# A change to a kernel

A Trainium2 kernel in Tile for eight cores. Each change is traced through the code before it is run; then its result is given, and at the end why.

## The inputs

From the reference program:

~~~python
kernel_name = 'mk_sandwich_d1_jaxref_r8_5de0bf'
~~~

The reference program's inputs, by name, type and shape, before any split over the cores:

~~~text
L0_attn_x: bfloat16 [4, 1024, 128]
L0_attn_ln_g: bfloat16 [128]
L0_attn_ln_b: bfloat16 [128]
L0_attn_wq: bfloat16 [128, 1024]
L0_attn_bq: bfloat16 [1024]
L0_attn_wk: bfloat16 [128, 1024]
L0_attn_bk: bfloat16 [1024]
L0_attn_wv: bfloat16 [128, 1024]
L0_attn_bv: bfloat16 [1024]
L0_attn_w0: bfloat16 [1024, 128]
L0_attn_b0: bfloat16 [128]
L0_ffn_router_w: bfloat16 [8, 128]
L0_ffn_lora_down: bfloat16 [8, 16, 128]
L0_ffn_lora_up: bfloat16 [8, 128, 16]
~~~

## The kernel

This version passes the check below.

~~~python
import concourse.bass as bass
import concourse.tile as tile
from concourse import mybir
from concourse.dve_ops import TENSOR_TENSOR_REDUCE_ADD_MIN
from concourse.kernels.custom_comms.operand import get_peer_info
from concourse.libnrt import PhysicalAddress
from concourse.replica_groups import logical_to_physical_core_id
BF = mybir.dt.bfloat16
F32 = mybir.dt.float32
U32 = mybir.dt.uint32
ALU = mybir.AluOpType
ACT = mybir.ActivationFunctionType
X = mybir.AxisListType.X
ET = mybir.EngineType
GROUPS = [list(range(8))]
EPS = 1e-5
NB = 8
NS = 5
NT = 2
ORDER = (4, 0, 1, 5, 2, 3, 6, 7)
def input_shard_spec():
    return {
        "L0_attn_x": (("core_a", "core_b"), None, None),
        "L0_attn_wq": (None, "hbm"),
        "L0_attn_wk": (None, "hbm"),
        "L0_attn_wv": (None, "hbm"),
        "L0_attn_bq": ("hbm",),
        "L0_attn_bk": ("hbm",),
    }
def _peer(arm, rank):
    phys = logical_to_physical_core_id(arm.logical - arm.logical % 8 + rank, arm.node_id_4)
    info = get_peer_info(arm.pa, PhysicalAddress.from_phys(phys, node_id=arm.node_id_4))
    return info.peer_pid, info.peer_routing_id, info.peer_dma_mask
def _engines_between(arm, src, dst):
    base = arm.logical - arm.logical % 8
    a, b = (PhysicalAddress.from_phys(logical_to_physical_core_id(base + r, arm.node_id_4), node_id=arm.node_id_4)
            for r in (src, dst))
    return bin(get_peer_info(a, b).peer_dma_mask).count("1")
class Bank(float):
    pass
class Clock:
    def __init__(self):
        self.pe = self.dve = self.act = self.pool = 0.0
        self.s = [0.0] * NS
        self.si = 0
        self.tp = [0.0] * NT
        self.ti = 0
        self.o = 0.0
    def misc(self, until):
        self.s[self.si] = until
        self.si = (self.si + 1) % NS
    def on(self, eng, ns, after=0.0):
        t = max(getattr(self, eng), self.pe, after) + ns
        setattr(self, eng, t)
        return t
def kernel(tc, ins, outs):
    nc = tc.nc
    x_d, out_d = ins["L0_attn_x"], outs[0]
    half_v = nc.vector.snap(nc.vector.partition_id() % 2)
    def col(d):
        return d[:].rearrange("(c p) -> p c", p=128)
    import contextlib
    es = contextlib.ExitStack()
    with es:
        cp = es.enter_context(tc.sbuf_pool(name="const", bufs=1))
        wp = es.enter_context(tc.sbuf_pool(name="work", bufs=2))
        jp = es.enter_context(tc.sbuf_pool(name="junkp", bufs=4))
        ptp = es.enter_context(tc.sbuf_pool(name="pt", bufs=6))
        ps_s = es.enter_context(tc.psum_pool(name="ps_s", bufs=NS))
        ps_t = es.enter_context(tc.psum_pool(name="ps_t", bufs=NT))
        ps_o = es.enter_context(tc.psum_pool(name="ps_o", bufs=1))
        snd = [cp.tile([128, 2, 128], BF, name=f"snd{t}") for t in range(4)]
        rcv = [cp.tile([128, 128], BF, name=f"rcv{t}") for t in range(4)]
        gb = [cp.tile([128, 8, 128], BF, name=f"gb{t}") for t in range(4)]
        weffs = cp.tile([128, 128], BF, name="weffs")
        weffr = cp.tile([128, 2, 128], BF, name="weffr")
        x_sb = cp.tile([128, NB, 128], BF, name="x_sb")
        xv = x_d[0].rearrange("(t p h) e -> p t (h e)", h=2, p=128)
        wq = cp.tile([128, 512], BF, name="wq")
        wk = cp.tile([128, 512], BF, name="wk")
        wv = cp.tile([128, 512], BF, name="wv")
        small = cp.tile([128, 18], BF, name="small")
        w0 = cp.tile([128, 8, 128], BF, name="w0")
        b0b = cp.tile([128, 128], BF, name="b0b")
        x_own = cp.tile([128, 4, 128], BF, name="x_own")
        rw = cp.tile([8, 128], BF, name="rw")
        ld = cp.tile([128, 128], BF, name="ld")
        lu = cp.tile([128, 8, 16], BF, name="lu")
        nc.scalar.preload_act_table_set("natural_log_exp_and_others")
        nc.sync.dma_start(out=x_sb[:, 4:8].rearrange("p (t h) e -> p t (h e)", h=2), in_=xv[:, 2:4])
        nc.sync.dma_start(out=wq[:], in_=ins["L0_attn_wq"][:, :])
        nc.scalar.dma_start(out=small[:, 0:1], in_=col(ins["L0_attn_ln_g"]))
        nc.scalar.dma_start(out=small[:, 1:2], in_=col(ins["L0_attn_ln_b"]))
        nc.sync.dma_start(out=wk[:], in_=ins["L0_attn_wk"][:, :])
        nc.sync.dma_start(out=x_sb[:, 0:4].rearrange("p (t h) e -> p t (h e)", h=2), in_=xv[:, 0:2])
        nc.scalar.dma_start(out=small[:, 2:6], in_=col(ins["L0_attn_bq"]))
        nc.scalar.dma_start(out=small[:, 6:10], in_=col(ins["L0_attn_bk"]))
        nc.sync.dma_start(out=wv[:], in_=ins["L0_attn_wv"][:, :])
        ident = cp.tile([128, 128], BF, name="ident")
        mask = cp.tile([128, 1024], BF, name="mask")
        maskT = cp.tile([128, 128], BF, name="maskT")
        emask = cp.tile([128, 8], F32, name="emask")
        epst = cp.tile([128, 2], F32, name="epst")
        qT = cp.tile([128, 4, 1024], BF, name="qT")
        kT = cp.tile([128, 4, 1024], BF, name="kT")
        qab = cp.tile([128, 8, 1024], BF, name="qab")
        kab = cp.tile([128, 8, 1024], BF, name="kab")
        va = cp.tile([128, NB, 8, 65], BF, name="va")
        smallf = cp.tile([128, 10], F32, name="smallf")
        nc.vector.memset(mask[:, 512:1024], 0.0)
        nc.vector.memset(ident[:], 0.0)
        nc.vector.memset(epst[:, 0:1], EPS)
        nc.vector.memset(epst[:, 1:2], EPS * EPS)
        mhalf = cp.tile([128, 4], F32, name="mhalf")
        nc.vector.memset(mhalf[:], -0.5)
        nc.vector.memset(mask[:, 0:512], 0.0)
        zrow = cp.tile([8, 1024], BF, name="zrow")
        nc.vector.memset(maskT[:], 0.0)
        nc.gpsimd.affine_select(out=ident[:], in_=ident[:], compare_op=ALU.not_equal, fill=1.0,
                                base=0, pattern=[[-1, 128]], channel_multiplier=1)
        nc.gpsimd.affine_select(out=mask[:, 0:128], in_=mask[:, 0:128], compare_op=ALU.is_ge, fill=-1e30,
                                base=0, pattern=[[1, 128]], channel_multiplier=-1)
        nc.gpsimd.affine_select(out=maskT[:], in_=maskT[:], compare_op=ALU.is_ge, fill=-1e30,
                                base=0, pattern=[[-1, 128]], channel_multiplier=1)
        nc.gpsimd.memset(va[:, :, :, 64:65], 1.0)
        nc.gpsimd.memset(emask[:], 1.0)
        nc.gpsimd.affine_select(out=emask[:], in_=emask[:], compare_op=ALU.is_ge, fill=0.0,
                                base=0, pattern=[[-16, 8]], channel_multiplier=1)
        nc.gpsimd.affine_select(out=emask[:], in_=emask[:], compare_op=ALU.is_ge, fill=0.0,
                                base=15, pattern=[[16, 8]], channel_multiplier=-1)
        nc.gpsimd.tensor_copy(out=smallf[:, 0:2], in_=small[:, 0:2])
        nc.gpsimd.tensor_copy(out=smallf[:, 2:10], in_=small[:, 2:10])
        nmbs = [cp.tile([128, 2, 128], BF, name=f"nmb{k}") for k in range(3)]
        for t in nmbs:
            nc.gpsimd.memset(t[:].rearrange("p h c -> p (h c)").bitcast(U32), 0)
        nc.gpsimd.memset(kab[64:128].rearrange("p c n -> p (c n)").bitcast(U32), 0x3F803F80)
        nc.gpsimd.memset(qab[64:128].rearrange("p c n -> p (c n)").bitcast(U32), 0)
        mv = cp.tile([128, NB, 2], F32, name="mv")
        lnv = cp.tile([128, NB], F32, name="lnv")
        rs = cp.tile([128, NB], F32, name="rs")
        zn = cp.tile([128, NB, 128], BF, name="zn")
        xnT = cp.tile([128, NB * 128], BF, name="xnT")
        xhb = cp.tile([128, 4, 128], F32, name="xhb")
        mvo = cp.tile([128, 4, 2], F32, name="mvo")
        xc = cp.tile([128, 4, 128], F32, name="xc")
        own = cp.tile([128, 4, 128], F32, name="own")
        w0o = cp.tile([128, 4, 128], BF, name="w0o")
        weff = cp.tile([128, 128], BF, name="weff")
        rwT = cp.tile([128, 8], BF, name="rwT")
        luT = cp.tile([128, 128], BF, name="luT")
        coll = es.enter_context(tc.collective(replica_groups=GROUPS, sems=9,
                                              shared_outs=[r[:] for r in rcv] + [g[:] for g in gb] + [weffr[:]]))
        es.enter_context(tc.manual_schedule(engines={ET.PE, ET.Activation, ET.DVE}))
        warm = ps_t.tile([128, 512], F32, name="warm", tag="tp")
        for _ in range(11):
            nc.tensor.matmul(warm[:], lhsT=mask[:, 512:640], rhs=mask[:, 512:1024], start=True, stop=True)
        def ln_stats(hh):
            ts = range(hh * 4, hh * 4 + 4)
            sts = []
            for t in ts:
                st = wp.tile([128, 6], F32, name="st", bufs=4)
                nc.vector.bn_stats(out=st[:], in_=x_sb[:, t])
                sts.append(st)
            for t, st in zip(ts, sts):
                nc.vector.bn_aggr(out=mv[:, t], in_=st[:])
            tsl = slice(hh * 4, hh * 4 + 4)
            nc.scalar.activation(out=lnv[:, tsl], in_=mv[:, tsl, 1], func=ACT.Ln, bias=epst[:, 1:2], scale=1.0 + EPS)
            nc.scalar.activation(out=rs[:, tsl], in_=lnv[:, tsl], func=ACT.Exp, scale=-0.5)
        warm2 = ps_o.tile([128, 512], F32, name="warm2", tag="op")
        def spin(n):
            nc.tensor.matmul(warm2[:, 0:n], lhsT=mask[:, 512:640], rhs=mask[:, 512:512 + n], start=True, stop=True)
        def ln_apply(hh):
            pT = ps_s.tile([128, 4, 128], BF, name="pT", tag="s")
            if hh == 0:
                for _ in range(5):
                    spin(512)
            for t in range(hh * 4, hh * 4 + 4):
                nc.vector.tensor_scalar(out=zn[:, t], in0=x_sb[:, t], scalar1=mv[:, t, 0:1], scalar2=rs[:, t:t + 1],
                                        op0=ALU.subtract, op1=ALU.mult)
                nc.tensor.transpose(pT[:, t - hh * 4], zn[:, t], ident[:])
                spin(192)
            if hh == 1:
                spin(512)
                spin(512)
            nc.scalar.activation(out=xnT[:, hh * 512:(hh + 1) * 512].rearrange("e (t p h) -> e t h p", t=2, h=2),
                                 in_=pT[:].rearrange("e (t h) p -> e t h p", h=2),
                                 func=ACT.Identity, scale=smallf[:, 0:1], bias=smallf[:, 1:2])
        m = Clock()
        done = {}
        def head(c, hh):
            return c // 2 * 4 + hh * 2 + c % 2
        def less_busy():
            return "act" if m.act <= m.dve + 100 else "dve"
        def copy(out, in_, c_dve, c_act):
            eng = less_busy()
            (nc.scalar.copy if eng == "act" else nc.vector.tensor_copy)(out=out, in_=in_)
            t = m.on(eng, c_act if eng == "act" else c_dve, m.pe + 60)
            m.misc(t + 300)
            return t
        def evac(eng, out, in_, bias):
            if eng == "act":
                nc.scalar.activation(out=out, in_=in_, func=ACT.Identity, bias=bias)
            else:
                nc.vector.tensor_scalar(out=out, in0=in_, scalar1=bias, scalar2=None, op0=ALU.add)
        by_head = []
        def copy_by_head(c, n):
            sl = slice(n * 512, (n + 1) * 512)
            cs = slice(c - 1, c + 1)
            for hh in range(2):
                hd = slice(head(c - 1, hh), head(c - 1, hh) + 2)
                rows = slice(hh * 64, hh * 64 + 64)
                nc.sync.dma_start(out=kab[0:64, hd, sl], in_=kT[rows, cs, sl])
                nc.sync.dma_start(out=qab[0:64, hd, sl], in_=qT[rows, cs, sl])
            done["by head", c // 2, n] = max(m.act, m.dve) + 3500
        def proj_qk(c, n):
            sl = slice(n * 512, (n + 1) * 512)
            for w, dst, b in ((wq, qT, 2), (wk, kT, 6)):
                p = ps_s.tile([128, 512], F32, name="pqk", tag="s")
                nc.tensor.matmul(p[:], lhsT=w[:, c * 128:(c + 1) * 128], rhs=xnT[:, sl], start=True, stop=True)
                m.pe = max(m.pe, m.s[m.si]) + 266
                eng = less_busy()
                evac(eng, dst[:, c, sl], p[:], smallf[:, b + c:b + 1 + c])
                m.s[m.si] = m.on(eng, 571 if eng == "act" else 658)
                m.si = (m.si + 1) % NS
            done["qk", c, n] = max(m.act, m.dve) + 60
            if c % 2:
                if n or ready:
                    copy_by_head(c, n)
                else:
                    by_head.append((c, n))
        def proj_v(j):
            p = ps_t.tile([128, 512], F32, name="pv", tag="tp")
            nc.tensor.matmul(p[:], lhsT=xnT[:, j * 128:(j + 1) * 128], rhs=wv[:], start=True, stop=True)
            m.pe = max(m.pe, m.tp[m.ti]) + 266
            eng = less_busy()
            (nc.scalar.copy if eng == "act" else nc.vector.tensor_copy)(
                out=va[:, j, :, 0:64], in_=p[:].rearrange("p (h d) -> p h d", h=8))
            m.tp[m.ti] = m.on(eng, 478 if eng == "act" else 598)
            m.ti = (m.ti + 1) % NT
            done["v", j] = m.tp[m.ti - 1]
        nmb = {}
        nm1 = {}
        left = {}
        fin = []
        fin_done = set()
        ready = {}
        def visit(i, banks):
            w = (NB - i) * 128
            if i not in nmb:
                nmb[i] = nmbs[len(nmb) % 3]
                nm1[i] = wp.tile([128, 2, 4], F32, name="nm1") if w > 512 else None
            m.pe += 110
            segs = []
            for pair in banks:
                sps = [ps_s.tile([128, 512], F32, name="sp", tag="s") for _ in pair]
                m.pe = max(m.pe, m.s[m.si], m.s[(m.si + 1) % NS])
                o = 0
                for k in range(len(pair[0])):
                    for sp, bank in zip(sps, pair):
                        c, hh, s, n = bank[k]
                        rows = slice(hh * 64, hh * 64 + 64)
                        nc.tensor.matmul(sp[:, o:o + n], lhsT=qT[rows, c, i * 128:(i + 1) * 128],
                                         rhs=kT[rows, c, i * 128 + s:i * 128 + s + n], start=True, stop=True)
                        segs.append((sp[:, o:o + n], bank[k]))
                    m.pe += n * 0.513 + 4
                    o += n
                for bank in pair:
                    for (_, _, _, n) in bank:
                        m.on("dve", n * 1.04 + 78, m.pe + 100)
                    m.s[m.si] = m.dve + 80
                    m.si = (m.si + 1) % NS
            m.pe += 110
            for sp, (c, hh, s, n) in segs:
                k = hh * 2 + c % 2
                last = s + n == w
                junk = jp.tile([128, 512], BF, name="junk")
                nc.vector.custom_op(TENSOR_TENSOR_REDUCE_ADD_MIN, out=junk[:, 0:n], in0=sp,
                                    in1=mask[:, s:s + n], s0=3e38 if s == 0 else nm1[i][:, c // 2, k:k + 1], s1=-1.0,
                                    accum_out=(nmb if last else nm1)[i][:, c // 2, k:k + 1])
                if last:
                    left[i, c // 2] = left.get((i, c // 2), 4) - 1
                    if not left[i, c // 2]:
                        fin.append((m.dve + 700, i, c // 2))
        def finish_max(i, hf):
            fin_done.add((i, hf))
            isl = slice(i * 128, (i + 1) * 128)
            pm = ps_s.tile([128, 128], BF, name="pm", tag="s")
            nc.tensor.transpose(pm[:], nmb[i][:, hf], ident[:])
            m.pe += 70
            yield m.pe + 150
            nmr = wp.tile([4, 128], BF, name="nmr", bufs=8)
            copy(nmr[:], pm[0:4, :], 131, 158)
            nc.sync.dma_start(out=qab[64:65, 4 * hf:4 * hf + 4, isl], in_=nmr[:])
            ready[i, hf] = m.s[m.si - 1] + 2000
            while by_head:
                copy_by_head(*by_head.pop(0))
        hT = {}
        ho = {}
        state = {"o": None}
        def st_exp(i, blocks):
            isl = slice(i * 128, (i + 1) * 128)
            in_s = not a_q and m.s[m.si] < m.tp[m.ti]
            tp = (ps_s if in_s else ps_t).tile([128, 4, 128], F32, name="tp", tag="s" if in_s else "tp")
            m.pe = max(m.pe, m.s[m.si] if in_s else m.tp[m.ti])
            for k, (c, hh, j) in enumerate(blocks):
                if j == i:
                    nc.tensor.matmul(tp[:, k], lhsT=ident[:], rhs=maskT[:], start=True, stop=False)
                    m.pe += 69
                nc.tensor.matmul(tp[:, k], lhsT=kab[:, head(c, hh), j * 128:(j + 1) * 128], rhs=qab[:, head(c, hh), isl],
                                 start=j != i, stop=True)
                m.pe += 69
            pt = ptp.tile([128, 4, 128], BF, name="pt")
            nc.scalar.activation(out=pt[:], in_=tp[:], func=ACT.Exp, scale=0.125)
            free = m.on("act", 478, m.pe + 100) + 150
            if in_s:
                m.misc(free)
            else:
                m.tp[m.ti] = free
                m.ti = (m.ti + 1) % NT
            return pt, m.act + 300
        def av(i, blocks, pt):
            for k, (c, hh, j) in enumerate(blocks):
                h = c * 2 + hh
                hx = h % 4
                if hx == 0 and j == i:
                    if a_q or m.o < max(m.pe, m.s[m.si]):
                        state["o"], state["os"] = ps_o.tile([128, 4, 65], F32, name="op", tag="op"), None
                        m.pe = max(m.pe, m.o)
                        m.o = m.pe + 1e4
                    else:
                        state["o"], state["os"] = ps_s.tile([128, 4, 65], F32, name="op", tag="s"), m.si
                        m.pe = max(m.pe, m.s[m.si])
                        m.misc(m.pe + 3000)
                op = state["o"]
                nc.tensor.matmul(op[:, hx], lhsT=pt[:, k], rhs=va[:, j, h], start=j == i, stop=j == NB - 1)
                m.pe += 36
                if hx == 3 and j == NB - 1:
                    gens.append([norm(i, h // 4, op), 0.0, True])
                    step(gens[-1])
        def norm(i, g, op):
            if g == 0:
                ho[i] = wp.tile([128, 512], BF, name="ho", bufs=3)
            hov = ho[i][:, g * 256:(g + 1) * 256].rearrange("p (h d) -> p h d", h=4)
            rz = wp.tile([128, 4], F32, name="rz", bufs=6)
            rzb = rz[:].unsqueeze(2).to_broadcast([128, 4, 64])
            if not a_q:
                ob = state["os"]
                if ob is None:
                    m.o = m.pe + 900
                yield m.pe + 200
                nc.vector.reciprocal(out=rz[:], in_=op[:, :, 64])
                nc.vector.tensor_tensor(out=hov, in0=op[:, :, 0:64], in1=rzb, op=ALU.mult)
                free = m.on("dve", 530, m.pe + 100)
                if ob is None:
                    m.o = free
                else:
                    m.s[ob] = free
                yield Bank(free + 100)
            else:
                oe = wp.tile([128, 4, 65], F32, name="oe", bufs=4)
                nc.scalar.copy(out=oe[:], in_=op[:])
                m.o = m.on("act", 268, m.pe + 100) + 80
                yield m.o
                nc.vector.reciprocal(out=rz[:], in_=oe[:, :, 64])
                nc.gpsimd.tensor_tensor(out=hov, in0=oe[:, :, 0:64], in1=rzb, op=ALU.mult)
                m.on("dve", 94)
                yield Bank(m.on("pool", 570, m.dve + 100) + 100)
            if g == 1:
                yield from tail(i)
            elif i == ORDER[-1]:
                state["hold"] = True
                yield from transpose_half(i, 0)
        gens = []
        def open_gens():
            if not b_q and not c_q and av_q and v_start() < m.pe + 600:
                return []
            return [g for g in gens if g[2]] if state.get("hold") else gens
        def due(g):
            return max(g[1], m.s[m.si]) if isinstance(g[1], Bank) else g[1]
        def step(g):
            state["gen"] = g
            try:
                g[1] = next(g[0])
            except StopIteration:
                gens.remove(g)
        def out_proj(t, po, g):
            for c in (2 * g, 2 * g + 1):
                for bb in range(2):
                    nc.tensor.matmul(po[:, bb], lhsT=hT[t][:, c].rearrange("d (p h) -> d h p", h=2)[:, bb], rhs=w0o[:, c],
                                     start=c == bb == 0, stop=c == 3 and bb == 1)
            m.pe += 4 * 69
        def transpose_half(i, g):
            ph = ps_s.tile([128, 2, 128], BF, name="ph", tag="s")
            for c in range(2):
                nc.tensor.transpose(ph[:, c], ho[i][:, (g * 2 + c) * 128:(g * 2 + c + 1) * 128], ident[:])
            m.pe += 2 * 69
            yield m.pe + 150
            nc.vector.tensor_copy(out=hT[i // 2][:, 2 * g:2 * g + 2, i % 2 * 128:i % 2 * 128 + 128], in_=ph[:])
            m.misc(m.on("dve", 200))
            yield Bank(m.dve + 60)
        def tail(i):
            t = i // 2
            first = t not in hT
            if first:
                hT[t] = wp.tile([128, 4, 256], BF, name="hT")
            last = i == ORDER[-1]
            cols = slice(i % 2 * 128, i % 2 * 128 + 128)
            if last:
                second = transpose_half(i, 1)
                yield next(second)
                po = ps_s.tile([128, 2, 128], F32, name="po", tag="s")
                out_proj(t, po, 0)
                m.misc(m.pe + 2000)
                yield from second
                out_proj(t, po, 1)
            else:
                ph = ps_s.tile([128, 4, 128], BF, name="ph", tag="s")
                for c in range(4):
                    nc.tensor.transpose(ph[:, c], ho[i][:, c * 128:(c + 1) * 128], ident[:])
                m.pe += 4 * 69
                yield m.pe + 150
                if b_q:
                    te = copy(hT[t][:, :, cols], ph[:], 330, 478)
                else:
                    nc.scalar.copy(out=hT[t][:, :, cols], in_=ph[:])
                    te = m.on("act", 478, m.pe + 60)
                    m.misc(te)
                if first:
                    return
                yield Bank(te + 100)
                po = ps_s.tile([128, 2, 128], F32, name="po", tag="s")
                for g in range(2):
                    out_proj(t, po, g)
            yield m.pe + 150
            nc.scalar.copy(out=snd[t][:], in_=po[:])
            ms, m.si = m.si, (m.si + 1) % NS
            m.s[ms] = m.on("act", 270, m.pe + 100) + 500
            sent = m.act
            yield m.act + 100
            for arm in tc.SwitchCoreId([ET.Pool], n=128):
                r = arm.logical % 8
                p = _peer(arm, r ^ 1)
                coll.remote_dma(rcv[t][:], snd[t][:, 1 - r % 2], remote_sem=coll.sems[t], pid=p[0], routing_id=p[1],
                                dma_engine_mask=p[2])
            coll.wait_inc(coll.sems[t], 16, acquire=[rcv[t][:]])
            m.on("pool", 500, sent)
            if not b_q and not last:
                m.s[ms] = sent + 2200
                yield sent + 1300
            nc.vector.tensor_tensor(out=own[:, t], in0=po[:, bass.ds(half_v, 1)].rearrange("p o e -> p (o e)"),
                                    in1=xhb[:, t], op=ALU.add)
            m.s[ms] = m.on("dve", 200) + 80
            if last:
                state["hold"], state["sent"], state["last"] = False, True, state["gen"]
            yield sent + 900
            yield from post(t)
        def rsqrt(out, var):
            nc.gpsimd.tensor_scalar(out=out, in0=var, scalar1=EPS, scalar2=None, op0=ALU.add)
            nc.gpsimd.tensor_tensor(out=out, in0=out, in1=mhalf[:, 0:out.shape[1]], op=ALU.pow)
        def sum_sq(in_, name, psum=False):
            if not a_q and not psum:
                sq = wp.tile([128, 128], BF, name="sqv", bufs=4)
                ss = wp.tile([128, 1], F32, name=name, bufs=4)
                nc.vector.scalar_tensor_tensor(out=sq[:], in0=in_, scalar=1.0 / 128, in1=in_, op0=ALU.mult, op1=ALU.mult,
                                               accum_out=ss[:])
                m.on("dve", 330)
                return ss
            sq = wp.tile([128, 128], BF, name="sq", bufs=4)
            ss = wp.tile([128, 1], F32, name=name, bufs=4)
            nc.scalar.activation(out=sq[:], in_=in_, func=ACT.Square, scale=128 ** -0.5, accum_out=ss[:])
            m.on("act", 300)
            return ss
        def rstd(ss, bias, name):
            r = wp.tile([128, 1], F32, name=name, bufs=4)
            if b_q and not a_q:
                nc.gpsimd.tensor_tensor(out=r[:], in0=ss[:], in1=bias, op=ALU.add)
                nc.gpsimd.tensor_tensor(out=r[:], in0=r[:], in1=mhalf[:, 0:1], op=ALU.pow)
                state["r"] = m.on("pool", 420, m.dve)
                return r
            nc.scalar.activation(out=r[:], in_=ss[:], func=ACT.Ln, bias=bias)
            nc.scalar.activation(out=r[:], in_=r[:], func=ACT.Exp, scale=-0.5)
            state["r"] = m.on("act", 450)
            return r
        def post(t):
            e, en, c_tt = (nc.vector, "dve", 202) if not a_q else (nc.gpsimd, "pool", 381)
            y = wp.tile([128, 128], F32, name="y", bufs=4)
            e.tensor_tensor(out=y[:], in0=own[:, t], in1=rcv[t][:], op=ALU.add)
            yield m.on(en, c_tt) + 100
            ss = sum_sq(y[:], "ssy")
            yield max(m.act, m.dve) + 60
            r1 = rstd(ss, epst[:, 0:1], "ry")
            yield state["r"] + 100
            xb = wp.tile([128, 128], BF, name="xb", bufs=4)
            x1 = wp.tile([128, 128], F32, name="x1", bufs=4)
            nc.vector.scalar_tensor_tensor(out=xb[:], in0=y[:], scalar=r1[:], in1=xc[:, t], op0=ALU.mult, op1=ALU.add)
            nc.vector.scalar_tensor_tensor(out=x1[:], in0=y[:], scalar=r1[:], in1=x_own[:, t], op0=ALU.mult,
                                           op1=ALU.add)
            yield Bank(m.on("dve", 420) - 100)
            pz = ps_s.tile([128, 128], BF, name="pz", tag="s")
            nc.tensor.transpose(pz[:], xb[:], ident[:])
            m.pe += 70
            ssx = sum_sq(xb[:], "ssx")
            eb = wp.tile([128, 1], F32, name="eb", bufs=4)
            nc.gpsimd.tensor_scalar(out=eb[:], in0=ssx[:], scalar1=EPS, scalar2=EPS * EPS, op0=ALU.mult, op1=ALU.add)
            yield m.pe + 150
            xT = wp.tile([128, 128], BF, name="xT", bufs=4)
            yield Bank(copy(xT[:], pz[:], 131, 158) + 100)
            if t == 0:
                z = wp.tile([128, 128], BF, name="z")
                rz = rstd(ssx, epst[:, 0:1], "rzz")
                yield state["r"] + 100
                nc.vector.tensor_scalar(out=z[:], in0=xb[:], scalar1=rz[:], scalar2=None, op0=ALU.mult)
                yield Bank(m.on("dve", 160) + 100)
                pz = ps_s.tile([128, 128], BF, name="pz", tag="s")
                nc.tensor.transpose(pz[:], z[:], ident[:])
                m.pe += 70
                yield m.pe + 150
                zT = wp.tile([128, 128], BF, name="zT")
                yield copy(zT[:], pz[:], 131, 158) + 100
                yield from gates(zT)
            state["gen"][2] = t == ORDER[-1] // 2
            yield Bank(m.pe)
            while not state.get("weff"):
                yield Bank(m.pe + 1000)
            pf = ps_s.tile([128, 128], F32, name="pf", tag="s")
            nc.tensor.matmul(pf[:], lhsT=xT[:], rhs=weff[:], start=True, stop=False)
            nc.tensor.matmul(pf[:], lhsT=xT[:], rhs=ident[:], start=False, stop=True)
            m.pe += 140
            yield m.pe + 150
            if a_q or b_q:
                f = wp.tile([128, 128], F32, name="f", bufs=4)
                yield copy(f[:], pf[:], 198, 158) + 100
            else:
                f = pf
                m.misc(m.pe + 2000)
            ss = sum_sq(f[:], "ssf", f is pf)
            yield max(m.act, m.dve) + 60
            r3 = rstd(ss, eb[:], "rf")
            yield state["r"] + 100
            nc.vector.scalar_tensor_tensor(out=gb[t][:, 0], in0=f[:], scalar=r3[:], in1=x1[:], op0=ALU.mult, op1=ALU.add)
            m.on("dve", 202)
            for arm in tc.SwitchCoreId([ET.Pool], n=128):
                r = arm.logical % 8
                if r == 0:
                    n = sum(_engines_between(arm, s, 0) for s in range(1, 8))
                    coll.wait_inc(coll.sems[4 + t], n, acquire=[gb[t][:, 1:8]])
                else:
                    p = _peer(arm, 0)
                    coll.remote_dma(gb[t][:, r], gb[t][:, 0], remote_sem=coll.sems[4 + t], pid=p[0], routing_id=p[1],
                                    dma_engine_mask=p[2])
            state.setdefault("stored", []).append(t)
        def store(t):
            ov = out_d[:, :, :].rearrange("b (t p h) e -> t p b (h e)", h=2, p=128)[t]
            for arm in tc.SwitchCoreId([ET.SP], n=128):
                if arm.logical % 8 == 0:
                    nc.sync.dma_start(out=ov, in_=gb[t][:].rearrange("p (b h) e -> p b (h e)", h=2))
        def prep_late():
            nc.sync.dma_start(out=w0[:], in_=ins["L0_attn_w0"][:, :].rearrange("(c p) e -> p c e", p=128))
            nc.sync.dma_start(out=small[:, 10:18], in_=col(ins["L0_attn_bv"]))
            nc.sync.dma_start(out=b0b[:], in_=ins["L0_attn_b0"][:].partition_broadcast(128))
            half_s = nc.sync.snap(nc.sync.partition_id() % 2)
            nc.sync.dma_start(out=x_own[:], in_=x_d[0].rearrange("(t p h) e -> h p t e", h=2, p=128)[bass.ds(half_s, 1)]
                              .rearrange("o p t e -> (o p) t e"))
            nc.sync.dma_start(out=rw[:], in_=ins["L0_ffn_router_w"][:, :])
            nc.sync.dma_start(out=ld[:], in_=ins["L0_ffn_lora_down"][:, :, :].rearrange("e r h -> (e r) h"))
            nc.sync.dma_start(out=lu[:], in_=ins["L0_ffn_lora_up"][:, :, :].rearrange("e h r -> h e r"))
            yield m.pe + 7000
            bvb = cp.tile([128, 8, 128], BF, name="bvb")
            ro = cp.tile([128, 4], F32, name="ro")
            nc.vector.tensor_copy(out=mvo[:], in_=mv[:].rearrange("p (t h) s -> p t h s", h=2)[:, :, bass.ds(half_v, 1)]
                                  .rearrange("p t o s -> p t (o s)"))
            rsqrt(ro[:], mvo[:, :, 1])
            nc.gpsimd.tensor_copy(out=bvb[:], in_=small[:, 10:18].unsqueeze(2).to_broadcast([128, 8, 128]))
            nc.vector.tensor_copy(out=w0o[:], in_=w0[:, bass.ds(half_v * 4, 4)])
            mw = cp.tile([128, 6], F32, name="mw")
            nc.vector.tensor_reduce(out=mw[:, 0:4], in_=w0o[:], axis=X, op=ALU.add)
            nc.gpsimd.tensor_scalar(out=mw[:, 0:4], in0=mw[:, 0:4], scalar1=1.0 / 128, scalar2=None, op0=ALU.mult)
            nc.gpsimd.tensor_tensor(out=w0o[:], in0=w0o[:], in1=mw[:, 0:4].unsqueeze(2).to_broadcast([128, 4, 128]),
                                    op=ALU.subtract)
            nc.gpsimd.tensor_tensor(out=xc[:], in0=x_own[:], in1=mvo[:, :, 0:1].to_broadcast([128, 4, 128]),
                                    op=ALU.subtract)
            m.on("pool", 5000)
            m.on("dve", 900)
            yield Bank(m.pool + 200)
            pb = ps_s.tile([128, 128], F32, name="pb", tag="s")
            for c in range(8):
                nc.tensor.matmul(pb[:], lhsT=bvb[:, c], rhs=w0[:, c], start=c == 0, stop=c == 7)
            m.pe += 8 * 69
            yield m.pe + 150
            bias = cp.tile([128, 128], F32, name="bias")
            nc.vector.tensor_tensor(out=bias[:], in0=pb[:], in1=b0b[:], op=ALU.add)
            m.misc(m.on("dve", 202))
            yield m.dve + 100
            nc.vector.tensor_reduce(out=mw[:, 4:5], in_=bias[:], axis=X, op=ALU.add)
            nc.gpsimd.tensor_scalar(out=mw[:, 5:6], in0=mw[:, 4:5], scalar1=-1.0 / 128, scalar2=None, op0=ALU.mult)
            nc.gpsimd.tensor_scalar(out=bias[:], in0=bias[:], scalar1=mw[:, 5:6], scalar2=None, op0=ALU.add)
            for s in (i // 2 for i in ORDER[::2]):
                nc.gpsimd.tensor_scalar(out=xhb[:, s], in0=xc[:, s], scalar1=ro[:, s:s + 1], scalar2=None, op0=ALU.mult)
                nc.gpsimd.tensor_tensor(out=xhb[:, s], in0=xhb[:, s], in1=bias[:], op=ALU.add)
            m.on("dve", 202)
            m.on("pool", 4000, m.dve)
            yield Bank(m.pe + 300)
            prw = ps_s.tile([128, 136], BF, name="prw", tag="s")
            nc.tensor.transpose(prw[:, 0:8], rw[:], ident[0:8, 0:8])
            nc.tensor.transpose(prw[:, 8:136], lu[:].rearrange("p e r -> p (e r)"), ident[:])
            m.pe += 140
            yield m.pe + 150
            luf = cp.tile([128, 128], F32, name="luf")
            nc.scalar.copy(out=rwT[:], in_=prw[:, 0:8])
            nc.scalar.activation(out=luf[:], in_=prw[:, 8:136], func=ACT.Identity, accum_out=mw[:, 4:5])
            m.misc(m.on("act", 300))
            nc.gpsimd.tensor_scalar(out=mw[:, 5:6], in0=mw[:, 4:5], scalar1=-1.0 / 128, scalar2=None, op0=ALU.mult)
            nc.gpsimd.tensor_scalar(out=luT[:], in0=luf[:], scalar1=mw[:, 5:6], scalar2=None, op0=ALU.add)
        def gates(zT0):
            z0b = cp.tile([128, 128], BF, name="z0b")
            nc.gpsimd.tensor_copy(out=z0b[:], in_=zT0[:, 0:1].to_broadcast([128, 128]))
            yield Bank(m.on("pool", 200) + 100)
            plg = ps_s.tile([128, 8], F32, name="plg", tag="s")
            nc.tensor.matmul(plg[:], lhsT=z0b[:], rhs=rwT[:], start=True, stop=True)
            lg = cp.tile([128, 8], F32, name="lg")
            nc.vector.tensor_copy(out=lg[:], in_=plg[:])
            top = cp.tile([128, 8], F32, name="top")
            nc.vector.max(out=top[:], in_=lg[:])
            neg = cp.tile([128, 1], F32, name="neg")
            nc.vector.tensor_scalar(out=neg[:], in0=top[:, 0:1], scalar1=-1.0, scalar2=None, op0=ALU.mult)
            sel = cp.tile([128, 8], F32, name="sel")
            nc.vector.tensor_scalar(out=sel[:], in0=lg[:], scalar1=top[:, 1:2], scalar2=None, op0=ALU.is_ge)
            yield m.on("dve", 600, m.pe + 100) + 60
            ex = cp.tile([128, 8], F32, name="ex")
            nc.scalar.activation(out=ex[:], in_=lg[:], func=ACT.Exp, bias=neg[:])
            yield m.on("act", 193) + 100
            zs = cp.tile([128, 3], F32, name="zs")
            em = cp.tile([128, 8], F32, name="em")
            nc.vector.scalar_tensor_tensor(out=ex[:], in0=ex[:], scalar=1.0, in1=sel[:], op0=ALU.mult, op1=ALU.mult,
                                           accum_out=zs[:, 0:1])
            nc.vector.scalar_tensor_tensor(out=em[:], in0=ex[:], scalar=1.0, in1=emask[:], op0=ALU.mult, op1=ALU.mult,
                                           accum_out=zs[:, 1:2])
            nc.vector.reciprocal(out=zs[:, 2:3], in_=zs[:, 0:1])
            ldg = cp.tile([128, 128], BF, name="ldg")
            nc.vector.tensor_scalar(out=ldg[:], in0=ld[:], scalar1=zs[:, 1:2], scalar2=zs[:, 2:3], op0=ALU.mult,
                                    op1=ALU.mult)
            yield Bank(m.on("dve", 900) + 60)
            pw = ps_s.tile([128, 128], F32, name="pw", tag="s")
            nc.tensor.matmul(pw[:], lhsT=ldg[:], rhs=luT[:], start=True, stop=True)
            nc.vector.tensor_copy(out=weffs[:], in_=pw[:])
            for arm in tc.SwitchCoreId([ET.Pool], n=128):
                p = _peer(arm, (arm.logical % 8) ^ 1)
                coll.remote_dma(weffr[:, 1], weffs[:], remote_sem=coll.sems[8], pid=p[0], routing_id=p[1],
                                dma_engine_mask=p[2])
            nc.gpsimd.tensor_copy(out=weffr[:, 0], in_=weffs[:])
            coll.wait_inc(coll.sems[8], 16, acquire=[weffr[:, 1]])
            yield m.on("pool", 700, m.dve) + 900
            nc.vector.tensor_copy(out=weff[:], in_=weffr[:, bass.ds(half_v, 1)].rearrange("p o e -> p (o e)"))
            state["weff"] = True
            yield m.on("dve", 200) + 100
        def a_visits(i):
            w = (NB - i) * 128
            if w > 768:
                return [[[[(c, hh, s, min(512, w - s))] for hh in range(2)] for s in range(0, w, 512)] for c in range(4)]
            vis = [[[[(c, hh, 0, min(512, w))] for hh in range(2)] for c in cs] for cs in ((0, 1), (2, 3))] if w > 256 else []
            if w > 512 or w <= 256:
                s = 512 if w > 512 else 0
                per = 512 // (w - s)
                vis.append([[[(c, hh, s, w - s) for c in range(c0, min(4, c0 + per))] for hh in range(2)]
                            for c0 in range(0, 4, per)])
            return vis
        a_q = [(i, v) for i in ORDER[1:] for v in a_visits(i)]
        a_q = [(ORDER[0], [pair]) for v in a_visits(ORDER[0]) for pair in v] + a_q
        b_q = []
        for i in ORDER:
            blocks = [(c, hh, j) for c in range(4) for hh in range(2) for j in range(i, NB)]
            b_q += [(i, blocks[k:k + 4]) for k in range(0, len(blocks), 4)]
        c_q = [("qk", 0, 1), ("qk", 1, 1), ("ln",), ("qk", 2, 1), ("qk", 3, 1)] + [("qk", c, 0) for c in range(4)]
        c_q += [("v", j) for j in range(7, -1, -1)]
        av_q = []
        def a_start():
            i, v = a_q[0]
            need = {("qk", sg[0], n) for pair in v for bk in pair for sg in bk for n in {0 if i < 4 else 1, 1}}
            if not need <= done.keys():
                return None
            return max([m.pe, m.s[m.si], m.s[(m.si + 1) % NS], m.s[(m.si + 2 * len(v) - 1) % NS] - 380]
                       + [done[k] for k in need])
        def v_start():
            i, (c, hh, j) = av_q[0][1], av_q[0][2][0]
            new = (c * 2 + hh) % 4 == 0 and j == i
            return max(m.pe, av_q[0][0], m.o if new and a_q else 0, min(m.o, m.s[m.si]) if new else 0)
        def b_start():
            i, blocks = b_q[0]
            hf = max(c for (c, _, _) in blocks) // 2
            need = {("by head", c // 2, 0 if i < 4 else 1) for (c, _, _) in blocks}
            if (i, hf) not in ready or len(av_q) >= 4 or not need <= done.keys():
                return None
            return max([m.pe, m.tp[m.ti] if a_q else min(m.tp[m.ti], m.s[m.si]), ready[i, hf]] + [done[k] for k in need])
        half1 = cp.tile([128, 1], F32, name="half1")
        nc.vector.tensor_copy(out=half1[:], in_=epst[:, bass.ds(half_v, 1)])
        ln_stats(1)
        ln_apply(1)
        ln_stats(0)
        def fin_due(f):
            late = 1500 if a_q and sum((i, c[-1][0] // 2) in ready for i, c in b_q[:6]) == 6 else 0
            return max(f[0] + late, m.s[m.si])
        m.act = m.pe = m.dve = m.pool = 8000.0
        while a_q or b_q or c_q or av_q or fin:
            assert m.pe < 1e6
            for f in list(fin):
                if fin_due(f) <= m.pe + 60:
                    fin.remove(f)
                    gens.append([finish_max(f[1], f[2]), 0.0, True])
                    step(gens[-1])
            for g in sorted(open_gens(), key=lambda g: g[1]):
                if due(g) <= m.pe + 60:
                    step(g)
            cand = []
            if av_q and all(("v", j) in done for (_, _, j) in av_q[0][2]):
                cand.append((v_start(), 0, "v"))
            if a_q and (t := a_start()) is not None:
                cand.append((t, -2 if m.dve - m.pe < 700 else 3, "a"))
            if b_q and (t := b_start()) is not None:
                cand.append((t, -1 if m.act - m.pe < 800 else 2 if m.act - m.pe < 1400 else 4, "b"))
            urgent = a_q and a_start() is None or av_q and any(("v", j) not in done for (_, _, j) in av_q[0][2])
            if c_q:
                cand.append((max(m.pe, m.s[m.si], min(m.act, m.dve) - 600), -3 if urgent else 1.5, "c"))
            wait = [fin_due(f) for f in fin] + [due(g) for g in open_gens()]
            if not cand:
                m.pe = max(m.pe, min(wait))
                continue
            t, _, k = min(cand, key=lambda q: (max(q[0], m.pe + 60), q[1]))
            if state["o"] is None and min([t] + wait) > m.pe + 300:
                spin(512)
                m.pe += 220
                continue
            if wait and min(wait) < t:
                m.pe = max(m.pe, min(wait))
                continue
            if k == "a":
                i, v = a_q.pop(0)
                visit(i, v)
            elif k == "b":
                i, blocks = b_q.pop(0)
                m.pe = max(m.pe, t)
                pt, at = st_exp(i, blocks)
                av_q.append((at, i, blocks, pt))
            elif k == "v":
                at, i, blocks, pt = av_q.pop(0)
                m.pe = max(m.pe, at)
                av(i, blocks, pt)
            else:
                it = c_q.pop(0)
                if it[0] == "ln":
                    ln_apply(0)
                    m.pe = max(m.pe, m.dve + 200) + 1000
                    t = m.on("dve", 900)
                    m.on("act", 670, t + 300)
                    m.s[m.si] = m.act
                    m.si = (m.si + 1) % NS
                    late = prep_late()
                    gens.append([late, next(late), True])
                else:
                    (proj_qk if it[0] == "qk" else proj_v)(*it[1:])
        while gens:
            g = min(open_gens(), key=lambda g: g[1] - (300 if g is state.get("last") else 0))
            m.pe = max(m.pe, g[1])
            step(g)
            while state.get("sent") and state.get("stored"):
                store(state["stored"].pop(0))
~~~

## The check

Each version is built for the chip and then run in the instruction-level simulator with its race detector on. The run must end, and the outputs must be finite and agree with the reference within bounds. A version can fail by a data race, a semaphore race, a deadlock, NaN or inf, wrong values, a read of memory that it has not written, or a refusal by the build. The simulator fills memory that was never written with NaN and refuses most reads of bytes that still belong to an earlier tile. Tile gives a tile its slot at its first write; tiles of one tag take their slots in the order in which the code first writes them, while other ready work may be reordered; a deadlock over slots is found when the kernel is built.

## Change 1, to the kernel above

~~~diff
--- before.py
+++ after.py
@@ -71,7 +71,8 @@
         ps_o = es.enter_context(tc.psum_pool(name="ps_o", bufs=1))
         snd = [cp.tile([128, 2, 128], BF, name=f"snd{t}") for t in range(4)]
         rcv = [cp.tile([128, 128], BF, name=f"rcv{t}") for t in range(4)]
-        gb = [cp.tile([128, 8, 128], BF, name=f"gb{t}") for t in range(4)]
+        gbt = [cp.tile([128, n, 8, 128], BF, name=f"gb{k}") for k, n in enumerate((2, 1, 1))]
+        gb = {0: (0, 0), 2: (0, 1), 1: (1, 0), 3: (2, 0)}
         weffs = cp.tile([128, 128], BF, name="weffs")
         weffr = cp.tile([128, 2, 128], BF, name="weffr")
         x_sb = cp.tile([128, NB, 128], BF, name="x_sb")
@@ -149,7 +150,7 @@
         rwT = cp.tile([128, 8], BF, name="rwT")
         luT = cp.tile([128, 128], BF, name="luT")
         coll = es.enter_context(tc.collective(replica_groups=GROUPS, sems=9,
-                                              shared_outs=[r[:] for r in rcv] + [g[:] for g in gb] + [weffr[:]]))
+                                              shared_outs=[r[:] for r in rcv] + [g[:] for g in gbt] + [weffr[:]]))
         es.enter_context(tc.manual_schedule(engines={ET.PE, ET.Activation, ET.DVE}))
         warm = ps_t.tile([128, 512], F32, name="warm", tag="tp")
         for _ in range(11):
@@ -537,23 +538,30 @@
             yield max(m.act, m.dve) + 60
             r3 = rstd(ss, eb[:], "rf")
             yield state["r"] + 100
-            nc.vector.scalar_tensor_tensor(out=gb[t][:, 0], in0=f[:], scalar=r3[:], in1=x1[:], op0=ALU.mult, op1=ALU.add)
+            nc.vector.scalar_tensor_tensor(out=gbt[gb[t][0]][:, gb[t][1], 0], in0=f[:], scalar=r3[:], in1=x1[:], op0=ALU.mult, op1=ALU.add)
             m.on("dve", 202)
+            k = gb[t][0]
+            state[k] = state.get(k, 0) + 1
+            if state[k] < gbt[k].shape[1]:
+                return
+            g = gbt[k]
             for arm in tc.SwitchCoreId([ET.Pool], n=128):
                 r = arm.logical % 8
                 if r == 0:
                     n = sum(_engines_between(arm, s, 0) for s in range(1, 8))
-                    coll.wait_inc(coll.sems[4 + t], n, acquire=[gb[t][:, 1:8]])
+                    coll.wait_inc(coll.sems[4 + k], n, acquire=[g[:, :, 1:8]])
                 else:
                     p = _peer(arm, 0)
-                    coll.remote_dma(gb[t][:, r], gb[t][:, 0], remote_sem=coll.sems[4 + t], pid=p[0], routing_id=p[1],
-                                    dma_engine_mask=p[2])
-            state.setdefault("stored", []).append(t)
-        def store(t):
-            ov = out_d[:, :, :].rearrange("b (t p h) e -> t p b (h e)", h=2, p=128)[t]
+                    coll.remote_dma(g[:, :, r], g[:, :, 0],
+                                    remote_sem=coll.sems[4 + k], pid=p[0], routing_id=p[1], dma_engine_mask=p[2])
+            state.setdefault("stored", []).append(k)
+        def store(k):
+            ov = out_d[:, :, :].rearrange("b (t p h) e -> t p b (h e)", h=2, p=128)
             for arm in tc.SwitchCoreId([ET.SP], n=128):
                 if arm.logical % 8 == 0:
-                    nc.sync.dma_start(out=ov, in_=gb[t][:].rearrange("p (b h) e -> p b (h e)", h=2))
+                    for t in (t for t in gb if gb[t][0] == k):
+                        nc.sync.dma_start(out=ov[t],
+                                          in_=gbt[k][:, gb[t][1]].rearrange("p (b h) e -> p b (h e)", h=2))
         def prep_late():
             nc.sync.dma_start(out=w0[:], in_=ins["L0_attn_w0"][:, :].rearrange("(c p) e -> p c e", p=128))
             nc.sync.dma_start(out=small[:, 10:18], in_=col(ins["L0_attn_bv"]))
~~~

### Trace

**Step 1. Hunks.**
- Allocation: four `gb{t}` tiles [128, 8, 128] become `gbt[0]` [128, 2, 8, 128] and `gbt[1]`, `gbt[2]` [128, 1, 8, 128]. The name `gb` becomes a dict from t to (tile, row): 0→(0,0), 2→(0,1), 1→(1,0), 3→(2,0).
- Collective: `shared_outs` lists the three `gbt` tiles, and `sems=9` stays.
- `post`: the final DVE write goes to `gbt[..][:, row, 0]`. A counter `state[k]` makes an incomplete tile return early. Gather, wait and semaphore are indexed by k. `stored` receives k.
- `store`: takes k and issues one SP DMA per t of that tile.

**Step 2. Space and names.** Before: 4 × 8 × 128 × 2 = 8192 bytes per partition. After: 4096 + 2048 + 2048 = 8192. The names `gb0`, `gb1`, `gb2` are distinct and come from a pool with `bufs=1`, each allocated once. `gb` is used as a tile nowhere else: `shared_outs`, `post` and `store` are all rewritten. In `post`, the locals `k` and `g` are assigned before their first use, since no earlier line of `post` reads either.

**Step 3. Which posts run, and in what order?** `tail(i)` returns at `if first: return` for the first block of each t. With ORDER (4, 0, 1, 5, 2, 3, 6, 7): 4 opens t=2, 0 opens t=0, 1 finishes t=0, 5 finishes t=2, 2 opens t=1, 3 finishes t=1, 6 opens t=3, and 7 finishes t=3. Each t therefore reaches `post` once. The nominal order is 0, 2, 1, 3, which matches the pairing.

**Step 4. Could the counter miss or double a send?** For k=0, shape[1] is 2. The first arrival sets `state[0]` to 1, and 1 < 2 returns. The second sets it to 2 and falls through to the send. For k=1 and k=2, 1 < 1 is false, so both send at once. If t=2 overtook t=0 in the generators, the count would still reach 2 only after both DVE writes had been traced. The other keys of `state` are strings, so ints 0, 1, 2 collide with none. The early `return` ends `post`, then `tail` and `norm`, since nothing follows either `yield from`. `step` catches StopIteration and removes the generator.

**Step 5. Does the early return drop an ordering that something needed?** For t=0 the skipped lines are the Pool switch and the append. On rank 0 the switch held the wait on `coll.sems[4]`; on the others, the remote DMA. The wait protected only the slots written by peers, and their only reader is `store`. The merged wait acquires `g[:, :, 1:8]`, which covers both rows, and is traced before `stored.append(k)`. The later store of row 0 is thus still behind a wait that covers its bytes.

**Step 6. Does the send read both rows after they are written?** The source `g[:, :, 0]` is [128, 2, 128]: bytes 0–255 and 2048–2303 of the tile per partition. Row 0 slot 0 is written by DVE for t=0, and row 1 slot 0 for t=2. Both writes are traced before the send, and Tile tracks read-after-write through the tile access history, giving Pool its waits. No unwritten byte is sent.

**Step 7. Do the destinations overlap on rank 0?** Rank r writes `g[:, :, r]`: bytes 256r to 256r+255 and 2048+256r to 2048+256r+255. For r=1 that is 256–511 and 2304–2559; for r=7, 1792–2047 and 3840–4095. Rank 0's own DVE writes are 0–255 and 2048–2303. The envelope of a peer's two pieces does enclose 2048–2303, so a peer finishing early may write around rank 0's row 1 write. Are any bytes shared? None: the pieces are disjoint, and byte-wise there is no conflict.

**Step 8. Semaphore counts.** Each sender issues one remote DMA per k, now twice as large for k=0. The wait value `n` sums `_engines_between(arm, s, 0)` for s from 1 to 7. That is the popcount of the engine mask passed as `dma_engine_mask`, per DMA and not per byte. The outer dimension stays 128 partitions on both sides. Senders: 7 DMAs for 4+0, 7 for 4+1, 7 for 4+2. Semaphore 7 is neither raised nor awaited. Semaphore 8 still belongs to `weffr`. Each used one has a single wait, so increments from two gathers cannot mix.

**Step 9. Shape and access legality of the DMA.** `g[:, :, r]` and `g[:, :, 0]` both have partition as dim 0, then step 1024 count 2, then step 1 count 128. The Trainium skill's DMA page requires the SBUF partition to come from dim 0 only and the access to stay inside its row; both hold, the last element being 2047 of 2048. The last dim is contiguous, 256 bytes a run. At most 2 × 128 runs per side is far below 65,535 per engine. The k=1 and k=2 forms have a middle dim of 1.

**Step 10. Could the later gather deadlock Pool?** Rank 0's Pool blocks on semaphore 4 until every peer has sent k=0. A peer sends after its t=2 post, which needs `rcv[2]` from its pair. For rank 1 the sender is rank 0, whose `snd[2]` remote DMA was issued in `tail`. Could Pool on rank 0 take the gather wait first? The switch is one unit holding arms that read `g[:, :, 0]`, whose row 1 value comes through `y`, `own` and `rcv[2]`, so it depends on the t=2 exchange being past. The router exchange on semaphore 8 is also behind, because `weff` feeds `pf`. Later exchanges for t=1 and t=3 are not needed by any k=0 send. No cycle forms.

**Step 11. Store loop.** `store(k)` runs only once `sent` is true, inside `while gens`. The list may hold [0, 1], popped in order; popping 0 gives k=0, and truth is tested on the list, so k=0 is not skipped. k=0 emits DMAs for t=0 and t=2, k=1 for t=1, k=2 for t=3: all four output strips. The final post appends within a `step` in that loop, and the inner `while` follows directly, so the last tile is not left behind.

**Step 12. Store shapes.** `gbt[k][:, row]` is [128, 8, 128]; the rearrange gives [128, 4, 256]. `ov[t]` is the former expression with the index moved to the use: [128, b, 256]. Slot r = 2b + h keeps its meaning.

**Step 13. DVE operand.** The output `gbt[..][:, row, 0]` is [128, 128] bf16 at byte 0 or 2048, from partition 0, the same form as before. Inputs are unchanged, including the PSUM `f` of the final stage. `gbt[k].shape[1]` reads the declared shape of the tile.

**Step 14. Weighing.** No fault is found. The riskiest new access is the two-piece remote write into `gbt[0]` while rank 0 may still write row 1. It closes because `g[:, :, r]` with r ≥ 1 never names slot 0, and because `acquire=[g[:, :, 1:8]]` covers both rows before the stores. The remaining doubt is how the unprinted `remote_dma` handles a strided three-dimensional pattern. The forecast is that the version should pass.

Verdict before the run: it passes the check (chance of passing: 88 in 100).

### Result

The version was refused by the build.

~~~text
AssertionError: expected contiguous dims after the partition dim: ap=[[2048, 128], [1024, 2], [1, 128]]
~~~

## Trying a fix

The message rejects an access pattern whose dims after the partition dim are not contiguous. In `[[2048, 128], [1024, 2], [1, 128]]`, 2048 is the row of `gbt[0]` in elements, and two runs of 128 lie 1024 apart. That is `g[:, :, r]` or `g[:, :, 0]` in `coll.remote_dma`; the allocation `[128, n, 8, 128]` puts eight slots between the two strips of one rank. Before the change each operand was one run of 128. The repair must make both strips of a slot adjacent while keeping one send: order `[128, 8, n, 128]`. The final DVE write, the counter, the acquire and the send must follow. So must the store, whose `(h e)` merge no longer holds for n=2; one DMA per h keeps three dims. Splitting the remote DMA would undo the merging.

~~~diff
--- before.py
+++ after.py
@@ -72,5 +72,5 @@
         snd = [cp.tile([128, 2, 128], BF, name=f"snd{t}") for t in range(4)]
         rcv = [cp.tile([128, 128], BF, name=f"rcv{t}") for t in range(4)]
-        gbt = [cp.tile([128, n, 8, 128], BF, name=f"gb{k}") for k, n in enumerate((2, 1, 1))]
+        gbt = [cp.tile([128, 8, n, 128], BF, name=f"gb{k}") for k, n in enumerate((2, 1, 1))]
         gb = {0: (0, 0), 2: (0, 1), 1: (1, 0), 3: (2, 0)}
         weffs = cp.tile([128, 128], BF, name="weffs")
@@ -539,9 +539,9 @@
             r3 = rstd(ss, eb[:], "rf")
             yield state["r"] + 100
-            nc.vector.scalar_tensor_tensor(out=gbt[gb[t][0]][:, gb[t][1], 0], in0=f[:], scalar=r3[:], in1=x1[:], op0=ALU.mult, op1=ALU.add)
+            nc.vector.scalar_tensor_tensor(out=gbt[gb[t][0]][:, 0, gb[t][1]], in0=f[:], scalar=r3[:], in1=x1[:], op0=ALU.mult, op1=ALU.add)
             m.on("dve", 202)
             k = gb[t][0]
             state[k] = state.get(k, 0) + 1
-            if state[k] < gbt[k].shape[1]:
+            if state[k] < gbt[k].shape[2]:
                 return
             g = gbt[k]
@@ -550,17 +550,18 @@
                 if r == 0:
                     n = sum(_engines_between(arm, s, 0) for s in range(1, 8))
-                    coll.wait_inc(coll.sems[4 + k], n, acquire=[g[:, :, 1:8]])
+                    coll.wait_inc(coll.sems[4 + k], n, acquire=[g[:, 1:8]])
                 else:
                     p = _peer(arm, 0)
-                    coll.remote_dma(g[:, :, r], g[:, :, 0],
+                    coll.remote_dma(g[:, r].rearrange("p n e -> p (n e)"), g[:, 0].rearrange("p n e -> p (n e)"),
                                     remote_sem=coll.sems[4 + k], pid=p[0], routing_id=p[1], dma_engine_mask=p[2])
             state.setdefault("stored", []).append(k)
         def store(k):
-            ov = out_d[:, :, :].rearrange("b (t p h) e -> t p b (h e)", h=2, p=128)
+            ov = out_d[:, :, :].rearrange("b (t p h) e -> t h p b e", h=2, p=128)
             for arm in tc.SwitchCoreId([ET.SP], n=128):
                 if arm.logical % 8 == 0:
                     for t in (t for t in gb if gb[t][0] == k):
-                        nc.sync.dma_start(out=ov[t],
-                                          in_=gbt[k][:, gb[t][1]].rearrange("p (b h) e -> p b (h e)", h=2))
+                        for h in range(2):
+                            nc.sync.dma_start(out=ov[t, h],
+                                              in_=gbt[k][:, :, gb[t][1]].rearrange("p (b h) e -> p b h e", h=2)[:, :, h])
         def prep_late():
             nc.sync.dma_start(out=w0[:], in_=ins["L0_attn_w0"][:, :].rearrange("(c p) e -> p c e", p=128))
~~~

Slot r of `gbt[0]` becomes one run of 256 elements at 256r, so both remote operands are contiguous, and the ranks stay disjoint. The space stays 8192 bytes per partition, with one send per k and the same awaited count. The new risk lies in the eight strided stores: each h has matching [128, 4, 128] sides and fills its own interleaved half of the strip. The chance that another fault was hidden behind the refusal remains, but is small. Chance of passing: 86 in 100.

The patched version passed the check.

The pass confirms that the build accepts slots whose two strips are adjacent, and that outputs and detector stay clean in the simulator; it was not run on a chip. The patch cures the fault for the check and keeps the single send for t=0 and t=2. It gives up the one store per strip: each becomes two, with 256-byte runs in place of 512. No run tested the split store alone. The try's "eight slots between the two strips" is off by one: the step is eight slots, and seven slots lie between them.

## Why change 1 failed

The rule that decides comes from the message: the dims after the partition dim of a `coll.remote_dma` operand must be contiguous. The message does not name the call, but of the accesses to the merged tile only `g[:, :, r]` and `g[:, :, 0]` have the pattern it prints. Before the change `gb[t][:, r]` and `gb[t][:, 0]` kept it, each being one run of 128 elements per partition. `gbt[1]` and `gbt[2]` hold one strip each, so only the merged tile leaves a gap, of 896 elements.

On a chip. The build refuses this version, so no program exists and nothing reaches a chip.

The trace in hindsight. Step 9 went wrong. It derived the pattern exactly, "step 1024 count 2, then step 1 count 128", then passed it on the rules for an ordinary SBUF-side DMA: partition from dim 0, inside the row, few descriptors. It assumed that `coll.remote_dma` takes whatever such a DMA takes. Step 14 named that very doubt, yet left 88 on a pass.

The printed code gave a hint, not the rule: every passing call, on `rcv[t][:]`, `snd[t][:, 1 - r % 2]`, `weffr[:, 1]`, `weffs[:]`, `gb[t][:, r]` and `gb[t][:, 0]`, hands over one contiguous run per partition, and this change was the first to hand over two. The patched version returns to one run, of 256 elements for the merged tile.

Step 10 is false too where it says that rank 0's Pool blocks on semaphore 4. `coll.wait_inc` by default only declares the count and holds no engine; the later accesses of `g[:, :, 1:8]`, the stores, wait. Its conclusion of no cycle is not harmed by this.

To carry over. When a change merges several `remote_dma` transfers into one by slicing a wider tile, write out the source and destination patterns and check that the dims after the partition dim form one contiguous run; limits that hold for a plain DMA do not show that this call accepts a gap. Where there is a gap, reorder the tile so that the merged pieces are adjacent, and recheck every other view of it.
